# Offsetting the output, aggregation, compare and store semaphores by one, with matching wait values on all engines

A Trainium2 kernel in raw Bass, reviewed for correctness before it was run.

## The reference

~~~python
import numpy as np
import jax
import jax.numpy as jnp
def _softmax(x, axis=-1):
    return jax.nn.softmax(x, axis=axis)
def _gelu(x):
    return jax.nn.gelu(x, approximate=True)
def _silu(x):
    return jax.nn.silu(x)
def _sigmoid(x):
    return jax.nn.sigmoid(x)
def _layernorm(x, axis=-1, eps=1e-05):
    m = jnp.mean(x, axis=axis, keepdims=True)
    v = jnp.var(x, axis=axis, keepdims=True)
    return (x - m) / jnp.sqrt(v + eps)
def _scatter_add(tgt, idx, src, axis=0):
    return tgt.at[idx].add(src)
def _segment_sum(src, seg, n):
    return jax.ops.segment_sum(src, seg, n)
kernel_name = 'mk_adj_preln_d1_adj_r2_30c0c3'
def setup_inputs(seed: int=0):
    np.random.seed(seed)
    _w = jnp.asarray
    def _rec_inputs():
        import jax
        import jax.numpy as jnp
        _gk = jax.random.key(seed)
        x = -0.0002422 + 1 * jax.random.normal(jax.random.fold_in(_gk, 1), (8, 1024, 128), jnp.float32)
        _a = jax.random.bernoulli(jax.random.fold_in(_gk, 2), 0.00195312, (8, 1024, 1024))
        adj = _a.astype(jnp.int32)
        return (x, adj)
    x, adj = _rec_inputs()
    def _L0_gnn_setup():
        import jax, jax.numpy as jnp
        import numpy as np
        NEG_INF = -9000000000000000.0
        LEAKY_SLOPE = 0.2
        key = jax.random.key(seed)
        k1, k2, k3, k4, k5, k6 = jax.random.split(key, 6)
        B, N, D = (256, 200, 128)
        hidden = jax.random.normal(k1, (B, N, D), dtype=jnp.float32)
        adj = jax.random.randint(k2, (B, N, N), 0, 5, dtype=jnp.int32)
        a0 = jax.random.normal(k3, (D,), dtype=jnp.float32)
        a1 = jax.random.normal(k4, (D,), dtype=jnp.float32)
        a2 = jax.random.normal(k5, (D,), dtype=jnp.float32)
        a3 = jax.random.normal(k6, (D,), dtype=jnp.float32)
        return {'hidden': hidden, 'adj': adj, 'a0': a0, 'a1': a1, 'a2': a2, 'a3': a3}
    _L0_gnn_all = _L0_gnn_setup()
    _L0_gnn_in = {k: v for k, v in _L0_gnn_all.items() if k in ('a0', 'a1', 'a2', 'a3')}
    del _L0_gnn_all
    return {'x': x, 'adj': adj, 'L0_gnn_a0': _L0_gnn_in['a0'], 'L0_gnn_a1': _L0_gnn_in['a1'], 'L0_gnn_a2': _L0_gnn_in['a2'], 'L0_gnn_a3': _L0_gnn_in['a3']}
def reference(x, adj, L0_gnn_a0, L0_gnn_a1, L0_gnn_a2, L0_gnn_a3):
    import jax
    import jax.numpy as jnp
    def _L0_gnn_ref(hidden, adj, a0, a1, a2, a3):
        import jax, jax.numpy as jnp
        import numpy as np
        NEG_INF = -9000000000000000.0
        LEAKY_SLOPE = 0.2
        def edge_score(a):
            s = jnp.einsum('bid,bjd->bij', hidden * a, hidden)
            return jax.nn.leaky_relu(s, LEAKY_SLOPE)
        e0, e1, e2, e3 = (edge_score(a0), edge_score(a1), edge_score(a2), edge_score(a3))
        alpha = jnp.where(adj == 1, e0, NEG_INF)
        alpha = jnp.where(adj == 2, e1, alpha)
        alpha = jnp.where(adj == 3, e2, alpha)
        alpha = jnp.where(adj == 4, e3, alpha)
        alpha = jax.nn.softmax(alpha, axis=-1)
        return jnp.matmul(alpha, hidden)
    h = jnp.maximum(_layernorm(x, axis=-1), 0.0)
    x = x + _L0_gnn_ref(h, adj, L0_gnn_a0, L0_gnn_a1, L0_gnn_a2, L0_gnn_a3)
    return x
_drawn_inputs = setup_inputs
def setup_inputs(seed=0):
    import zlib
    import numpy as np
    out = dict(_drawn_inputs(seed))
    spreads = {}
    factors = {}
    for name, (base, spread) in spreads.items():
        noise = np.random.default_rng([zlib.crc32(name.encode()), seed]).standard_normal(out[name].shape)
        drawn = base * np.exp(spread * noise) if base else spread * noise
        out[name] = jnp.asarray(drawn.astype(out[name].dtype))
    for name, factor in factors.items():
        out[name] = (out[name] * factor).astype(out[name].dtype)
    return out
~~~

## The kernel before

This version passed the check below.

~~~python
from contextlib import ExitStack
import concourse.bass as bass
from concourse import mybir
F32 = mybir.dt.float32
BF16 = mybir.dt.bfloat16
I32 = mybir.dt.int32
U32 = mybir.dt.uint32
ALU = mybir.AluOpType
ACT = mybir.ActivationFunctionType
AX_X = mybir.AxisListType.X
P = 128
SLOPE = 0.2
EPS = 1e-5
BIG = 2.0 ** 90
FLAG_BELOW = -(2.0 ** 80)
def build(nc, x, adj, a0, a1, a2, a3, out):
    B, N, D = x.shape
    T = N // P
    BPI = 2
    K = BPI * T
    ITERS = B // BPI
    assert D == P and N == 1024 and B % BPI == 0
    HALF = N // 2
    ADJ_SLOTS = 4
    MASK_SLOTS = 4
    STORE = 4
    OUT_SLOTS = K // STORE
    STATS_STEPS, NORM_STEP, TURN_STEPS = (1, 2), 3, (4, 5)
    ctx = ExitStack()
    with ctx:
        def sb(name, shape, dt=F32):
            return ctx.enter_context(nc.sbuf_tensor(name, shape, dt))
        def ps(name, shape, dt=F32):
            return ctx.enter_context(nc.psum_tensor(name, shape, dt))
        def sem(name):
            return ctx.enter_context(nc.semaphore(name))
        ident = sb("ident", [P, P])
        neg_half = sb("neg_half", [P, T])
        a_col = sb("a_col", [P, 4])
        neg_a = sb("neg_a", [P, 4])
        x_sb = sb("x_sb", [P, 2, T, D])
        h_sb = sb("h_sb", [P, 2, T, D])
        hT = sb("hT", [P, 2, N])
        haT = sb("haT", [P, 4, N])
        stats = sb("stats", [P, T, 6])
        mv = sb("mv", [P, T, 2])
        neg_mean = sb("neg_mean", [P, T])
        var_eps = sb("var_eps", [P, T])
        rstd = sb("rstd", [P, T])
        adj_sb = sb("adj_sb", [P, ADJ_SLOTS, 2, N], I32)
        mask = sb("mask", [P, MASK_SLOTS, N], BF16)
        masked = sb("masked", [P, N])
        leaky = sb("leaky", [P, 2, N])
        prob = sb("prob", [P, 2, N])
        probT = sb("probT", [P, N])
        neg_max = sb("neg_max", [P, K])
        bias = sb("bias", [P, K])
        row_sum = sb("row_sum", [P, K])
        inv_sum = sb("inv_sum", [P, K])
        least = sb("least", [P, K])
        lane_least = sb("lane_least", [P, 1])
        all_least = sb("all_least", [1, 1])
        hit = sb("hit", [P, N], I32)
        flag = sb("flag", [1, 1], I32)
        o_sb = sb("o_sb", [P, OUT_SLOTS, STORE, D])
        scores = ps("scores", [P, 2, N])
        pT = ps("pT", [P, 2, HALF])
        agg = ps("agg", [P, D])
        turn = ps("turn", [P, HALF])
        a_loaded = sem("a_loaded")
        waits_taken = sem("waits_taken")
        x_loaded = [sem(f"x_loaded{i}") for i in range(2)]
        adj_loaded = [sem(f"adj_loaded{i}") for i in range(ADJ_SLOTS)]
        zeroed = sem("zeroed")
        ident_ready = sem("ident_ready")
        neg_a_ready = sem("neg_a_ready")
        stats_ready = sem("stats_ready")
        mv_ready = sem("mv_ready")
        moments_ready = sem("moments_ready")
        rstd_ready = sem("rstd_ready")
        normed = sem("normed")
        h_ready = sem("h_ready")
        turned = sem("turned")
        hT_ready = sem("hT_ready")
        haT_ready = sem("haT_ready")
        mask_ready = sem("mask_ready")
        scores_ready = sem("scores_ready")
        masked_ready = sem("masked_ready")
        bias_ready = sem("bias_ready")
        leaky_ready = sem("leaky_ready")
        prob_ready = sem("prob_ready")
        pT_ready = sem("pT_ready")
        probT_ready = sem("probT_ready")
        agg_ready = sem("agg_ready")
        inv_ready = sem("inv_ready")
        o_ready = sem("o_ready")
        least_ready = sem("least_ready")
        lane_least_ready = sem("lane_least_ready")
        lanes_turned = sem("lanes_turned")
        all_least_ready = sem("all_least_ready")
        hit_ready = sem("hit_ready")
        picked0 = sem("picked0")
        picked = sem("picked")
        compared = sem("compared")
        least_of_row = sem("least_of_row")
        flag_ready = sem("flag_ready")
        stored = [sem(f"stored{i}") for i in range(OUT_SLOTS)]
        x_v = x.rearrange("b (t p) d -> b p t d", p=P)
        out_v = out.rearrange("b (t p) d -> b p t d", p=P)
        adj_v = adj.rearrange("b (t p) n -> b p t n", p=P)
        def stand_alone(eng):
            eng.sem_inc(waits_taken, 1)
        with nc.Block() as block:
            @block.sync
            def _(eng):
                def load_x(b, slot):
                    eng.dma_start(x_sb[:, slot], x_v[b]).then_inc(x_loaded[slot], 16)
                def load_adj(b, t):
                    slot = t // 2 % ADJ_SLOTS
                    eng.dma_start(adj_sb[:, slot], adj_v[b, :, t:t + 2, :]).then_inc(adj_loaded[slot], 16)
                def store(b, q, slot, done):
                    eng.wait_ge(o_ready, done)
                    eng.dma_start(out_v[b, :, STORE * q:STORE * (q + 1), :],
                                  o_sb[:, slot]).then_inc(stored[slot], 16)
                def store_of(it, q):
                    store(it * BPI + q * STORE // T, q % (T // STORE), q, it * K + (q + 1) * STORE)
                def body(it, last):
                    for k in range(0, K, 2):
                        if k % T == 0 and not (last and k):
                            eng.wait_ge(o_ready, it * K + k)
                            load_x(it * BPI + k // T + 1, (k // T + 1) % 2)
                        ahead = k + 2 * ADJ_SLOTS
                        if not (last and ahead >= K):
                            eng.wait_ge(mask_ready, it * K + k + 2)
                            load_adj(it * BPI + ahead // T, ahead % T)
                        if k and k % STORE == 0:
                            store_of(it, k // STORE - 1)
                    store_of(it, OUT_SLOTS - 1)
                load_x(0, 0)
                for i, a in enumerate((a0, a1, a2, a3)):
                    eng.dma_start(a_col[:, i:i + 1], a.rearrange("(d o) -> d o", o=1)).then_inc(a_loaded, 16)
                for s in range(ADJ_SLOTS):
                    load_adj(0, 2 * s)
                with eng.Fori(0, ITERS - 1) as it:
                    body(it, False)
                body(ITERS - 1, True)
                for s in stored:
                    eng.wait_ge(s, 16 * ITERS)
                eng.wait_ge(flag_ready, 1)
                with eng.If(eng.value_load(flag[0:1, 0:1]) != 0):
                    with eng.Fori(0, B) as b:
                        eng.wait_ge(o_ready, (b + B) * T)
                        load_x(b, 0)
                        eng.wait_ge(compared, b * T)
                        for s in range(ADJ_SLOTS):
                            load_adj(b, 2 * s)
                        for q in range(T // STORE):
                            store(b, q, q, (b + B) * T + (q + 1) * STORE)
                    for q in range(T // STORE):
                        eng.wait_ge(stored[q], 16 * (ITERS + B))
            @block.gpsimd
            def _(eng):
                def convert(loads, k):
                    eng.wait_ge(adj_loaded[k // 2 % ADJ_SLOTS], 16 * loads)
                    stand_alone(eng)
                    eng.tensor_scalar(mask[:, k % MASK_SLOTS], adj_sb[:, k // 2 % ADJ_SLOTS, k % 2].bitcast(U32),
                                      -BIG, BIG, ALU.mult, ALU.add).then_inc(mask_ready, 1)
                def normalise(c, slot):
                    eng.wait_ge(mv_ready, (c + 1) * T)
                    stand_alone(eng)
                    eng.tensor_scalar(neg_mean[:, :], mv[:, :, 0], -1.0, 0.0, ALU.mult, ALU.add).then_inc(moments_ready, 1)
                    eng.tensor_scalar(var_eps[:, :], mv[:, :, 1], EPS, 1.0, ALU.add, ALU.mult).then_inc(moments_ready, 1)
                    eng.wait_ge(moments_ready, 2 * c + 2)
                    eng.tensor_tensor(rstd[:, :], var_eps[:, :], neg_half[:, :], ALU.pow).then_inc(rstd_ready, 1)
                    eng.wait_ge(rstd_ready, c + 1)
                    stand_alone(eng)
                    for t in range(T):
                        eng.tensor_scalar(h_sb[:, slot, t], x_sb[:, slot, t], neg_mean[:, t:t + 1], rstd[:, t:t + 1],
                                          ALU.add, ALU.mult).then_inc(normed, 1)
                    eng.wait_ge(normed, (c + 1) * T)
                    stand_alone(eng)
                    eng.tensor_scalar(h_sb[:, slot], h_sb[:, slot], 3.0e38, 0.0, ALU.min, ALU.max).then_inc(h_ready, 1)
                def body(it, last):
                    for k in range(K):
                        ahead = k + MASK_SLOTS
                        if not (last and ahead >= K):
                            eng.wait_ge(masked_ready, it * K + k + 1)
                            convert(it * (K // 2 // ADJ_SLOTS) + ahead // 2 // ADJ_SLOTS + 1, ahead)
                        if k % T == NORM_STEP and not (last and k > T):
                            c = it * BPI + k // T + 1
                            eng.wait_ge(agg_ready, (c - 1) * T)
                            normalise(c, (k // T + 1) % 2)
                eng.memset(ident[:, :], 0.0).then_inc(zeroed, 1)
                eng.memset(neg_half[:, :], -0.5).then_inc(zeroed, 1)
                eng.wait_ge(zeroed, 2)
                eng.affine_select(out=ident[:, :], in_=ident[:, :], compare_op=ALU.not_equal, fill=1.0,
                                  base=0, pattern=[[-1, P]], channel_multiplier=1).then_inc(ident_ready, 1)
                normalise(0, 0)
                for k in range(MASK_SLOTS):
                    convert(1, k)
                with eng.Fori(0, ITERS - 1) as it:
                    body(it, False)
                body(ITERS - 1, True)
                eng.wait_ge(flag_ready, 1)
                with eng.If(eng.value_load(flag[0:1, 0:1]) != 0):
                    with eng.Fori(0, B) as b:
                        eng.wait_ge(agg_ready, (b + B) * T)
                        normalise(b + B, 0)
            @block.tensor
            def _(eng):
                def turn_h(c, slot, half):
                    eng.wait_ge(h_ready, c + 1)
                    eng.wait_ge(hT_ready, 2 * c + half)
                    for j in range(T // 2):
                        ins = eng.transpose(turn[:, j * P:(j + 1) * P], h_sb[:, slot, half * T // 2 + j], ident[:, :])
                    ins.then_inc(turned, 1)
                def score(bank, slot, t, which):
                    for j in range(2):
                        ins = eng.matmul(scores[:, bank, j * HALF:(j + 1) * HALF], haT[:, which, t * P:(t + 1) * P],
                                         hT[:, slot, j * HALF:(j + 1) * HALF], start=True, stop=True)
                    ins.then_inc(scores_ready, 1)
                def score_tile(it, k):
                    if k % T == 0:
                        eng.wait_ge(hT_ready, 2 * (it * BPI + k // T) + 2)
                        eng.wait_ge(haT_ready, 2 * (it * BPI + k // T) + 2)
                    if k >= 2:
                        eng.wait_ge(masked_ready, it * K + k - 1)
                    score(k % 2, k // T % 2, k % T, k // T % 2)
                def turn_prob(g, src):
                    eng.wait_ge(prob_ready, g + 1)
                    for j in range(2):
                        for i in range(T // 2):
                            b = j * T // 2 + i
                            ins = eng.transpose(pT[:, j, i * P:(i + 1) * P], prob[:, src, b * P:(b + 1) * P], ident[:, :])
                        ins.then_inc(pT_ready, 1)
                def aggregate(g, slot):
                    eng.wait_ge(o_ready, g)
                    for b in range(T):
                        if b % (T // 2) == 0:
                            eng.wait_ge(probT_ready, g * 2 + 1 + b // (T // 2))
                        ins = eng.matmul(agg[:, :], probT[:, b * P:(b + 1) * P], h_sb[:, slot, b],
                                         start=(b == 0), stop=(b == T - 1))
                    ins.then_inc(agg_ready, 1)
                def body(it, last):
                    for k in range(K):
                        turn_prob(it * K + k, k % 2)
                        if not (last and k + 2 >= K):
                            score_tile(it, k + 2)
                        aggregate(it * K + k, k // T)
                        if k % T in TURN_STEPS and not (last and k > T):
                            turn_h(it * BPI + k // T + 1, (k // T + 1) % 2, TURN_STEPS.index(k % T))
                eng.wait_ge(ident_ready, 1)
                for half in range(2):
                    turn_h(0, 0, half)
                score_tile(0, 0)
                score_tile(0, 1)
                with eng.Fori(0, ITERS - 1) as it:
                    body(it, False)
                body(ITERS - 1, True)
                eng.wait_ge(lane_least_ready, 1)
                eng.transpose(turn[0:1, 0:P], lane_least[:, :], ident[:, :]).then_inc(lanes_turned, 1)
                eng.wait_ge(flag_ready, 1)
                with eng.If(eng.value_load(flag[0:1, 0:1]) != 0):
                    with eng.Fori(0, B) as b:
                        for half in range(2):
                            turn_h(b + B, 0, half)
                        eng.wait_ge(hT_ready, 2 * (b + B) + 2)
                        eng.wait_ge(haT_ready, 2 * (b + B) + 2)
                        for t in range(T):
                            for a in range(4):
                                if a >= 2:
                                    eng.wait_ge(picked, 4 * (b * T + t) + a - 1)
                                score(a % 2, 0, t, a)
                            turn_prob((b + B) * T + t, 0)
                            aggregate((b + B) * T + t, 0)
            @block.scalar
            def _(eng):
                def copy_probT(g):
                    for j in range(2):
                        eng.wait_ge(pT_ready, g * 2 + j + 1)
                        nc.scalar.copy(probT[:, j * HALF:(j + 1) * HALF], pT[:, j]).then_inc(probT_ready, 1)
                def exponential(g, slot, col):
                    eng.wait_ge(leaky_ready, g + 1)
                    nc.scalar.activation(prob[:, slot], leaky[:, slot], ACT.Exp, bias=bias[:, col:col + 1], scale=-1.0,
                                         accum_out=row_sum[:, col:col + 1]).then_inc(prob_ready, 1)
                def copy_hT(c, slot, half):
                    eng.wait_ge(turned, c * 2 + half + 1)
                    nc.scalar.copy(hT[:, slot, half * HALF:(half + 1) * HALF], turn[:, :]).then_inc(hT_ready, 1)
                def body(it, last):
                    for k in range(K):
                        copy_probT(it * K + k)
                        if not (last and k + 1 >= K):
                            exponential(it * K + k + 1, (k + 1) % 2, (k + 1) % K)
                        if k % T in TURN_STEPS and not (last and k > T):
                            copy_hT(it * BPI + k // T + 1, (k // T + 1) % 2, TURN_STEPS.index(k % T))
                for half in range(2):
                    copy_hT(0, 0, half)
                exponential(0, 0, 0)
                with eng.Fori(0, ITERS - 1) as it:
                    body(it, False)
                body(ITERS - 1, True)
                eng.wait_ge(flag_ready, 1)
                with eng.If(eng.value_load(flag[0:1, 0:1]) != 0):
                    with eng.Fori(0, B) as b:
                        for half in range(2):
                            copy_hT(b + B, 0, half)
                        for t in range(T):
                            exponential((b + B) * T + t, 0, t)
                            copy_probT((b + B) * T + t)
            @block.vector
            def _(eng):
                def moments(c, slot, tiles):
                    for t in tiles:
                        eng.bn_stats(stats[:, t], x_sb[:, slot, t]).then_inc(stats_ready, 1)
                    eng.wait_ge(stats_ready, c * T + tiles[-1] + 1)
                    stand_alone(eng)
                    for t in tiles:
                        eng.bn_aggr(mv[:, t], stats[:, t]).then_inc(mv_ready, 1)
                def scale_hT(c, src, half, slots):
                    eng.wait_ge(hT_ready, c * 2 + half + 1)
                    for slot, a in slots:
                        ins = eng.tensor_scalar(haT[:, slot, half * HALF:(half + 1) * HALF],
                                                hT[:, src, half * HALF:(half + 1) * HALF],
                                                neg_a[:, a:a + 1], None, ALU.mult)
                    ins.then_inc(haT_ready, 1)
                def leaky_relu(g, slot, col):
                    eng.scalar_tensor_tensor(bias[:, col:col + 1], neg_max[:, col:col + 1], SLOPE, neg_max[:, col:col + 1],
                                             op0=ALU.mult, op1=ALU.min).then_inc(bias_ready, 1)
                    eng.scalar_tensor_tensor(leaky[:, slot], masked[:, :], SLOPE, masked[:, :],
                                             op0=ALU.mult, op1=ALU.min).then_inc(leaky_ready, 1)
                def mask_scores(it, k):
                    col = k % K
                    if k == K:
                        eng.wait_ge(least_ready, it + 2)
                    eng.wait_ge(leaky_ready, it * K + k)
                    eng.wait_ge(mask_ready, it * K + k + 1)
                    eng.wait_ge(scores_ready, it * K + k + 1)
                    stand_alone(eng)
                    eng.tensor_tensor_reduce(masked[:, :], mask[:, k % MASK_SLOTS], scores[:, k % 2], 1.0, 3.0e38, ALU.add,
                                             ALU.min, neg_max[:, col:col + 1]).then_inc(masked_ready, 1)
                    eng.wait_ge(masked_ready, it * K + k + 1)
                    if k >= 2:
                        eng.wait_ge(prob_ready, it * K + k - 1)
                    leaky_relu(it * K + k, k % 2, col)
                def finish(g, k, slot, x_slot, t, stores):
                    eng.wait_ge(prob_ready, g + 1)
                    eng.reciprocal(inv_sum[:, k:k + 1], row_sum[:, k:k + 1]).then_inc(inv_ready, 1)
                    eng.wait_ge(inv_ready, g + 1)
                    eng.wait_ge(agg_ready, g + 1)
                    if k % STORE == 0:
                        eng.wait_ge(stored[slot], stores * 16)
                    eng.scalar_tensor_tensor(o_sb[:, slot, k % STORE], agg[:, :], inv_sum[:, k:k + 1],
                                             x_sb[:, x_slot, t], op0=ALU.mult, op1=ALU.add).then_inc(o_ready, 1)
                def body(it, last):
                    for k in range(K):
                        if not (last and k + 2 >= K):
                            mask_scores(it, k + 2)
                        if k % T in STATS_STEPS and not (last and k > T):
                            slot = (k // T + 1) % 2
                            eng.wait_ge(x_loaded[slot], (it + k // T + 1) * 16)
                            n = T // len(STATS_STEPS)
                            i = STATS_STEPS.index(k % T)
                            moments(it * BPI + k // T + 1, slot, range(i * n, (i + 1) * n))
                        finish(it * K + k, k, k // STORE, k // T, k % T, it)
                        if k % T in TURN_STEPS and not (last and k > T):
                            scale_hT(it * BPI + k // T + 1, (k // T + 1) % 2, TURN_STEPS.index(k % T), [((k // T + 1) % 2, 0)])
                        if k == K - 3:
                            eng.wait_ge(least_ready, it + 1)
                            eng.tensor_tensor(least[:, :], least[:, :], neg_max[:, :], ALU.min).then_inc(least_ready, 1)
                eng.memset(least[:, :], 3.0e38).then_inc(least_ready, 1)
                eng.wait_ge(a_loaded, 64)
                eng.tensor_scalar(neg_a[:, :], a_col[:, :], -1.0, None, ALU.mult).then_inc(neg_a_ready, 1)
                eng.wait_ge(x_loaded[0], 16)
                moments(0, 0, range(T))
                eng.wait_ge(neg_a_ready, 1)
                for half in range(2):
                    scale_hT(0, 0, half, [(0, 0)])
                mask_scores(0, 0)
                mask_scores(0, 1)
                with eng.Fori(0, ITERS - 1) as it:
                    body(it, False)
                body(ITERS - 1, True)
                eng.wait_ge(least_ready, ITERS + 1)
                eng.tensor_reduce(lane_least[:, :], least[:, :], AX_X, ALU.min).then_inc(lane_least_ready, 1)
                eng.wait_ge(lanes_turned, 1)
                eng.tensor_reduce(all_least[:, :], turn[0:1, 0:P], AX_X, ALU.min).then_inc(all_least_ready, 1)
                eng.wait_ge(all_least_ready, 1)
                eng.tensor_scalar(flag[:, :], all_least[:, :], FLAG_BELOW, None, ALU.is_lt).then_inc(flag_ready, 1)
                eng.wait_ge(flag_ready, 1)
                with eng.If(eng.value_load(flag[0:1, 0:1]) != 0):
                    with eng.Fori(0, B) as b:
                        eng.wait_ge(x_loaded[0], (b + B // 2 + 1) * 16)
                        moments(b + B, 0, range(T))
                        for half in range(2):
                            scale_hT(b + B, 0, half, [(a, a) for a in range(4)])
                        for t in range(T):
                            slot = t // 2 % ADJ_SLOTS
                            eng.wait_ge(adj_loaded[slot], 16 * (b + 1 + B * T // 2 // ADJ_SLOTS))
                            eng.wait_ge(leaky_ready, (b + B) * T + t)
                            eng.memset(masked[:, :], BIG).then_inc(picked0, 1)
                            for a in range(4):
                                eng.wait_ge(picked, 4 * (b * T + t) + a)
                                eng.tensor_scalar(hit[:, :], adj_sb[:, slot, t % 2], float(a + 1), None,
                                                  ALU.is_equal).then_inc(hit_ready, 1)
                                eng.wait_ge(hit_ready, 4 * (b * T + t) + a + 1)
                                if a == 0:
                                    eng.wait_ge(picked0, b * T + t + 1)
                                if a == 3:
                                    eng.sem_inc(compared, 1)
                                eng.wait_ge(scores_ready, B * T + 4 * (b * T + t) + a + 1)
                                stand_alone(eng)
                                eng.copy_predicated(masked[:, :], hit[:, :], scores[:, a % 2]).then_inc(picked, 1)
                            eng.wait_ge(picked, 4 * (b * T + t) + 4)
                            eng.tensor_reduce(neg_max[:, t:t + 1], masked[:, :], AX_X, ALU.min).then_inc(least_of_row, 1)
                            eng.wait_ge(least_of_row, b * T + t + 1)
                            leaky_relu(b, 0, t)
                            finish((b + B) * T + t, t, t // STORE, 0, t, b + ITERS)
_INS = ["x", "adj", "L0_gnn_a0", "L0_gnn_a1", "L0_gnn_a2", "L0_gnn_a3"]
def kernel(**inputs):
    import numpy as np
    import concourse.bacc as bacc
    from concourse.bass_utils import run_bass_kernel_spmd
    nc = bacc.Bacc("TRN2", target_bir_lowering=False, num_devices=1)
    arrays, args = {}, []
    for name in _INS:
        a = np.ascontiguousarray(inputs[name])
        arrays[f"in_{name}"] = a
        args.append(nc.dram_tensor(f"in_{name}", a.shape, mybir.dt.from_np(a.dtype), kind="ExternalInput").ap())
    shape = inputs["x"].shape
    args.append(nc.dram_tensor("out", shape, F32, kind="ExternalOutput").ap())
    build(nc, *args)
    r = run_bass_kernel_spmd(nc, [arrays], core_ids=[0])
    return r.results[0]["out"]
~~~

## The change

The change removes waits inside the rolled loops whose target works out to zero on the first trip. Each affected semaphore (`o_ready`, `agg_ready`, `compared` and the four `stored`) gets one increment at the start from the engine that owns it, and every wait on it is raised by one. The order between engines stays as it was. In the fallback path, the first wait on `picked` in each tile is dropped, because the tile before has already waited for that count.

~~~diff
--- before.py
+++ after.py
@@ -118,25 +118,27 @@
                 def load_adj(b, t):
                     slot = t // 2 % ADJ_SLOTS
                     eng.dma_start(adj_sb[:, slot], adj_v[b, :, t:t + 2, :]).then_inc(adj_loaded[slot], 16)
                 def store(b, q, slot, done):
-                    eng.wait_ge(o_ready, done)
+                    eng.wait_ge(o_ready, done + 1)
                     eng.dma_start(out_v[b, :, STORE * q:STORE * (q + 1), :],
                                   o_sb[:, slot]).then_inc(stored[slot], 16)
                 def store_of(it, q):
                     store(it * BPI + q * STORE // T, q % (T // STORE), q, it * K + (q + 1) * STORE)
                 def body(it, last):
                     for k in range(0, K, 2):
                         if k % T == 0 and not (last and k):
-                            eng.wait_ge(o_ready, it * K + k)
+                            eng.wait_ge(o_ready, it * K + k + 1)
                             load_x(it * BPI + k // T + 1, (k // T + 1) % 2)
                         ahead = k + 2 * ADJ_SLOTS
                         if not (last and ahead >= K):
                             eng.wait_ge(mask_ready, it * K + k + 2)
                             load_adj(it * BPI + ahead // T, ahead % T)
                         if k and k % STORE == 0:
                             store_of(it, k // STORE - 1)
                     store_of(it, OUT_SLOTS - 1)
+                for s in stored:
+                    eng.sem_inc(s, 1)
                 load_x(0, 0)
                 for i, a in enumerate((a0, a1, a2, a3)):
                     eng.dma_start(a_col[:, i:i + 1], a.rearrange("(d o) -> d o", o=1)).then_inc(a_loaded, 16)
                 for s in range(ADJ_SLOTS):
@@ -144,21 +146,21 @@
                 with eng.Fori(0, ITERS - 1) as it:
                     body(it, False)
                 body(ITERS - 1, True)
                 for s in stored:
-                    eng.wait_ge(s, 16 * ITERS)
+                    eng.wait_ge(s, 16 * ITERS + 1)
                 eng.wait_ge(flag_ready, 1)
                 with eng.If(eng.value_load(flag[0:1, 0:1]) != 0):
                     with eng.Fori(0, B) as b:
-                        eng.wait_ge(o_ready, (b + B) * T)
+                        eng.wait_ge(o_ready, (b + B) * T + 1)
                         load_x(b, 0)
-                        eng.wait_ge(compared, b * T)
+                        eng.wait_ge(compared, b * T + 1)
                         for s in range(ADJ_SLOTS):
                             load_adj(b, 2 * s)
                         for q in range(T // STORE):
                             store(b, q, q, (b + B) * T + (q + 1) * STORE)
                     for q in range(T // STORE):
-                        eng.wait_ge(stored[q], 16 * (ITERS + B))
+                        eng.wait_ge(stored[q], 16 * (ITERS + B) + 1)
             @block.gpsimd
             def _(eng):
                 def convert(loads, k):
                     eng.wait_ge(adj_loaded[k // 2 % ADJ_SLOTS], 16 * loads)
@@ -187,9 +189,9 @@
                             eng.wait_ge(masked_ready, it * K + k + 1)
                             convert(it * (K // 2 // ADJ_SLOTS) + ahead // 2 // ADJ_SLOTS + 1, ahead)
                         if k % T == NORM_STEP and not (last and k > T):
                             c = it * BPI + k // T + 1
-                            eng.wait_ge(agg_ready, (c - 1) * T)
+                            eng.wait_ge(agg_ready, (c - 1) * T + 1)
                             normalise(c, (k // T + 1) % 2)
                 eng.memset(ident[:, :], 0.0).then_inc(zeroed, 1)
                 eng.memset(neg_half[:, :], -0.5).then_inc(zeroed, 1)
                 eng.wait_ge(zeroed, 2)
@@ -203,9 +205,9 @@
                 body(ITERS - 1, True)
                 eng.wait_ge(flag_ready, 1)
                 with eng.If(eng.value_load(flag[0:1, 0:1]) != 0):
                     with eng.Fori(0, B) as b:
-                        eng.wait_ge(agg_ready, (b + B) * T)
+                        eng.wait_ge(agg_ready, (b + B) * T + 1)
                         normalise(b + B, 0)
             @block.tensor
             def _(eng):
                 def turn_h(c, slot, half):
@@ -233,9 +235,9 @@
                             b = j * T // 2 + i
                             ins = eng.transpose(pT[:, j, i * P:(i + 1) * P], prob[:, src, b * P:(b + 1) * P], ident[:, :])
                         ins.then_inc(pT_ready, 1)
                 def aggregate(g, slot):
-                    eng.wait_ge(o_ready, g)
+                    eng.wait_ge(o_ready, g + 1)
                     for b in range(T):
                         if b % (T // 2) == 0:
                             eng.wait_ge(probT_ready, g * 2 + 1 + b // (T // 2))
                         ins = eng.matmul(agg[:, :], probT[:, b * P:(b + 1) * P], h_sb[:, slot, b],
@@ -248,8 +250,9 @@
                             score_tile(it, k + 2)
                         aggregate(it * K + k, k // T)
                         if k % T in TURN_STEPS and not (last and k > T):
                             turn_h(it * BPI + k // T + 1, (k // T + 1) % 2, TURN_STEPS.index(k % T))
+                eng.sem_inc(agg_ready, 1)
                 eng.wait_ge(ident_ready, 1)
                 for half in range(2):
                     turn_h(0, 0, half)
                 score_tile(0, 0)
@@ -345,11 +348,11 @@
                 def finish(g, k, slot, x_slot, t, stores):
                     eng.wait_ge(prob_ready, g + 1)
                     eng.reciprocal(inv_sum[:, k:k + 1], row_sum[:, k:k + 1]).then_inc(inv_ready, 1)
                     eng.wait_ge(inv_ready, g + 1)
-                    eng.wait_ge(agg_ready, g + 1)
+                    eng.wait_ge(agg_ready, g + 2)
                     if k % STORE == 0:
-                        eng.wait_ge(stored[slot], stores * 16)
+                        eng.wait_ge(stored[slot], stores * 16 + 1)
                     eng.scalar_tensor_tensor(o_sb[:, slot, k % STORE], agg[:, :], inv_sum[:, k:k + 1],
                                              x_sb[:, x_slot, t], op0=ALU.mult, op1=ALU.add).then_inc(o_ready, 1)
                 def body(it, last):
                     for k in range(K):
@@ -366,8 +369,10 @@
                             scale_hT(it * BPI + k // T + 1, (k // T + 1) % 2, TURN_STEPS.index(k % T), [((k // T + 1) % 2, 0)])
                         if k == K - 3:
                             eng.wait_ge(least_ready, it + 1)
                             eng.tensor_tensor(least[:, :], least[:, :], neg_max[:, :], ALU.min).then_inc(least_ready, 1)
+                eng.sem_inc(o_ready, 1)
+                eng.sem_inc(compared, 1)
                 eng.memset(least[:, :], 3.0e38).then_inc(least_ready, 1)
                 eng.wait_ge(a_loaded, 64)
                 eng.tensor_scalar(neg_a[:, :], a_col[:, :], -1.0, None, ALU.mult).then_inc(neg_a_ready, 1)
                 eng.wait_ge(x_loaded[0], 16)
@@ -398,9 +403,10 @@
                             eng.wait_ge(adj_loaded[slot], 16 * (b + 1 + B * T // 2 // ADJ_SLOTS))
                             eng.wait_ge(leaky_ready, (b + B) * T + t)
                             eng.memset(masked[:, :], BIG).then_inc(picked0, 1)
                             for a in range(4):
-                                eng.wait_ge(picked, 4 * (b * T + t) + a)
+                                if a:
+                                    eng.wait_ge(picked, 4 * (b * T + t) + a)
                                 eng.tensor_scalar(hit[:, :], adj_sb[:, slot, t % 2], float(a + 1), None,
                                                   ALU.is_equal).then_inc(hit_ready, 1)
                                 eng.wait_ge(hit_ready, 4 * (b * T + t) + a + 1)
                                 if a == 0:
~~~

## The check

The check is the build for the chip, then a run in the instruction-level simulator with its race detector on. The run must end, and the outputs must be finite and agree with the reference within bounds. The ways it can end:

A. it passes
B. a data race: two accesses to the same memory (SBUF, PSUM or DRAM) that nothing orders, a PSUM bank conflict among them
C. a semaphore race: a wait that different increments can meet, or an increment or clear that is not ordered with a wait and can change what the wait sees
D. deadlock or hang: instructions wait on each other for ever, whether the build finds the cycle, the simulator stops, or the run times out
E. NaN or inf turns up in an output or on the way
F. wrong values: finite, but they differ from the reference by more than the check allows
G. a read of memory that was never written or still holds another tile's data, or an access out of bounds
H. the build refuses the kernel: no space, an operand or instruction that the hardware rules do not allow, or a check of the builder such as low-precision accumulation
I. the chip stops the program with an error

## The review, before the run

The dataflow, shapes, operands and arithmetic are untouched. What can break is a wait that missed its offset, an increment in the wrong place, or a semaphore with two kinds of incrementer. Constants: B=8, T=8, BPI=2, K=16, ITERS=4, STORE=4, OUT_SLOTS=4.

**`o_ready`.** Vector adds 1 before its prologue, then 1 per `finish`.
- Its waits are in `store` (`done + 1`), the `load_x` guard (`it * K + k + 1`), the fallback (`(b + B) * T + 1`) and `aggregate` (`g + 1`). No other wait exists, and all four moved.
- `aggregate(0)` needs 1, which the initial increment alone gives.
- `aggregate(g)` needs g finishes plus 1, so `agg` in PSUM is still not overwritten before vector has read it.
- The last store of the main path needs 64+1, and 64 finishes supply it.

**`agg_ready`.** Tensor adds 1 before `wait_ge(ident_ready, 1)`, then 1 per `aggregate`.
- `finish` waits for `g + 2`, so `finish(0)` cannot pass on the initial 1 and still needs the real matmul group.
- gpsimd waits for `(c - 1) * T + 1`: 1 for c=1, 9 for c=2. Both keep the old meaning, so an `h_sb` slot is rewritten only after its last aggregation.
- The fallback wait moved too.

**`compared`.** Vector adds 1 at the start, and sync waits for `b * T + 1`. Eight increments per fallback trip match.

**`stored`, the least trusted place.** Each now has two sources: `eng.sem_inc(s, 1)` on sync, and 16 per store DMA.
- The Trainium skill's page "DMA: Bandwidth & Descriptors" advises a dedicated semaphore that is zero at first DMA use, with waits at multiples of 16. This departs from it, so a strict builder or detector could object.
- By count it is sound. Sync runs the increment before it issues any DMA, so the two sources are ordered.
- Vector's first wait is 1, and no store into that slot can be issued until four finishes after it.
- On trip 1 the wait is 17 = 1 + 16. At most one store per slot is outstanding, because the next one needs `o_ready` from finishes behind this wait. So 17 means all 16 parts of that store landed.
- The last main trip waits for 49 = 1 + 3·16, and the end for 65 = 1 + 4·16. The fallback's final wait is 16·12+1, since slots 0 and 1 get 4+8 stores.

**Different increments meeting one wait.** For `o_ready` and `agg_ready`, the initial increment and the later instruction-attached ones come from one engine in program order. Moreover, the first `finish` depends on `aggregate(0)`, which waits for the initial `o_ready`. No later increment can replace the first.

**Deadlock at start.** The initial increments precede every blocking wait on their engines. Vector's are ahead of `wait_ge(a_loaded, 64)`, and sync's are ahead of its first load. No cycle is added.

**Dropped `picked` wait.** With a=0, `hit` is overwritten after the previous tile's `copy_predicated` read it. That tile ended with `eng.wait_ge(picked, 4 * (b * T + t) + 4)` on the same engine, exactly the count dropped. This holds across the `Fori` back edge; on the very first tile the dropped wait was for 0. The waits for a=1..3 remain.

**Fallback.** `adj` is Bernoulli cast to int32, so it holds only 0 and 1. The mask is then BIG or 0, no row minimum falls below -2^80, and `flag` is 0. The branch is built but not run.

**Checked and safe.**
- Mask, score and probability handoffs (`mask_ready`, `masked_ready`, `scores_ready`, `prob_ready`, `pT_ready`) are unchanged.
- `x_sb` reuse keeps its guard: slot 0 reloads after 8 finishes, at wait 9.
- PSUM tensors and their accumulate flags are unchanged.
- The new wait values are the old loop expressions plus a constant.
- `sem_inc` was already used on vector and gpsimd. Its use on sync and tensor is new, and nothing shown restricts it.
- Numerics are identical to the passing version.

Chances: A 0.80, B 0.02, C 0.07, D 0.03, E 0.005, F 0.01, G 0.005, H 0.055, I 0.005.

Forecast: A

## The result

The version passed the check.

## Which parts matter

Each of these was run through the same check:

- the change without its part at lines 122 to 130 (from `eng.wait_ge(o_ready, done)`) of the kernel before: read memory that it had not written, or went out of bounds ("RuntimeError: Attempt to read data for sbuf tensor o_sb (id: 34) accessed memory that's partially uninitialized")
- the change without its part at lines 152 to 160 (from `eng.wait_ge(o_ready, (b + B) * T)`) of the kernel before: passed the check
- the change without its part at lines 349 to 402 (from `eng.wait_ge(agg_ready, g + 1)`) of the kernel before: read memory that it had not written, or went out of bounds ("RuntimeError: Attempt to read data for psum tensor agg (id: 3) accessed memory that's uninitialized")

## Why

The change shifts a handoff by one on both sides: the owner adds one increment at the start, and every wait on that semaphore asks for one more. It holds because no wait was left behind on the path that runs. The runs with a part left out show what two of those waits protect.

**`agg_ready` and `o_ready` around `agg`.** Tensor starts with `eng.sem_inc(agg_ready, 1)`, so a value of 1 no longer means that a matmul group has finished.
- The first `finish` has g = 0 and waits with `eng.wait_ge(agg_ready, g + 2)`. It needs the initial increment and the one on the last matmul of the first `aggregate`.
- In the other direction, `eng.wait_ge(o_ready, g + 1)` lets that first `aggregate` past this wait on vector's initial `eng.sem_inc(o_ready, 1)` alone. Each later one needs the `finish` before it.
- The run without lines 349 to 402 puts the old `g + 1` back in `finish`. It stopped with "Attempt to read data for psum tensor agg (id: 3) accessed memory that's uninitialized".
- The count explains it: a wait for 1 is met by tensor's initial increment before any matmul has written `agg`. That span also covers vector's two initial increments. Without vector's increment on `o_ready`, the first `aggregate` would itself wait for the first `finish`.

**`o_ready` and the stores.** Vector gives one initial increment and one per `finish`. The first store has done = 4 and now waits with `eng.wait_ge(o_ready, done + 1)`, so four tiles are in `o_sb`.
- The run without lines 122 to 130 waits for 4, which is 1 + 3. The fourth tile of that slot need not be written, and the tool reported `o_sb` as "partially uninitialized".
- That part also holds the `load_x` guard. With the old value, the reload of slot 0 at k = 8 could start after seven finishes, while the eighth still reads `x_sb`. That slip was not run on its own.

**`stored`.** Two sources raise these semaphores: sync's `eng.sem_inc(s, 1)` and the DMA's 16. The increment precedes every DMA in sync's order. Vector's waits of 1, 17, 33 and 49 are 1 + 16n, with at most one store per slot in flight. A full count therefore means that all earlier stores into the slot have landed. A leftover wait of 16 could pass with one of the sixteen parts missing; that was not run alone.

**The fallback.** The run without lines 152 to 160 passed, so this check does not need those offsets. `adj` holds only 0 and 1, so `flag` stays 0 and the branch is skipped.
- Two of the three waits would add little even if it ran. The preceding `store` on sync has already waited for the same `o_ready` count. From the second trip on, that count also implies the `compared` value, because the tile's finish follows that increment on vector.
- Only the closing wait on `stored` would weaken: 192 against 193.

**Not settled.** The gpsimd offsets, the initial increments on sync and tensor, and the final `16 * ITERS + 1` were not left out one by one. The fallback, with its dropped `picked` wait, rests on reading alone.

## On a chip

The Trainium skill's page "DMA: Bandwidth & Descriptors" asks for a dedicated DMA semaphore that is 0 at first DMA use, with waits at multiples of 16; the four `stored` semaphores start at 1 and are waited on at 16n + 1. The simulator pass does not show how a chip treats that, and nothing shown ran it on one. By the code, the fallback branch would also stay untried with these inputs.

## The review in hindsight

The review was right. The step that decided it was the search for each wait on each shifted semaphore, above all "`finish(0)` cannot pass on the initial 1 and still needs the real matmul group" and the count of 64+1 for the last store. The runs without those two parts failed on reads of `agg` and `o_sb`, the tensors that these waits hand over; the `o_sb` failure belongs to a first filling of a slot, not to the last store.

It called `stored` the least trusted place and kept 0.07 on C and 0.055 on H. The count it gave, 17 = 1 + 16 with one store per slot in flight, was sound, and neither the builder nor the race detector objected.

It said that the fallback is built but not run, which agrees with the pass when sync's own fallback offsets (lines 152 to 160) are left out. It did not note that sync's preceding `store` wait already covers two of the three shifted fallback waits at lines 152 to 160. This is a gap in detail and does not affect the forecast.

## What to carry to other kernels

When a semaphore gets an initial increment, list every wait on it and raise each one. A single old value can let its waiter go one step early, unless an earlier wait already covers it, and here that was a read of an unwritten `agg` or of a partly filled `o_sb`. For a semaphore that DMAs raise, an initial increment goes against the page named above, and this pass does not show it to be safe on a chip. Work out the first trip with numbers, asking whether the initial increment alone can meet the wait. A pass says nothing about waits inside a branch that the inputs never take: leaving out sync's fallback offsets at lines 152 to 160 passed too.
